# A change to a kernel

A Trainium2 kernel in raw Bass. Each change is traced through the code before it is run; then its result is given, and at the end why.

## The inputs

The reference program's inputs, by name, type and shape:

~~~text
L0_attn_x: float32 [16, 512, 128]
L0_attn_Wq: float32 [128, 128]
L0_attn_bq: float32 [128]
L0_attn_Wk: float32 [128, 128]
L0_attn_bk: float32 [128]
L0_attn_Wv: float32 [128, 128]
L0_attn_bv: float32 [128]
L0_attn_Wo: float32 [128, 128]
L0_attn_norm_w: float32 [8]
L0_ffn_in_proj_w: float32 [384, 128]
L0_ffn_in_proj_b: float32 [384]
L0_ffn_out_proj_w: float32 [128, 128]
L0_ffn_out_proj_b: float32 [128]
L0_ffn_ln1_g: float32 [128]
L0_ffn_ln1_b: float32 [128]
L0_ffn_ln2_g: float32 [128]
L0_ffn_ln2_b: float32 [128]
L0_ffn_wg: float32 [128, 8]
L0_ffn_w1: float32 [8, 128, 512]
L0_ffn_b1: float32 [8, 512]
L0_ffn_w2: float32 [8, 512, 128]
L0_ffn_b2: float32 [8, 128]
~~~

## The kernel

This version passes the check below. Parts that the changes do not touch are left out, as marked.

~~~python
from contextlib import ExitStack
import numpy as np
import concourse.bass as bass
from concourse import mybir
ALU = mybir.AluOpType
ACT = mybir.ActivationFunctionType
F32 = mybir.dt.float32
BF16 = mybir.dt.bfloat16
AX = mybir.AxisListType.X
P = 128
D = 128
LB, NS = 16, 512
# ... lines 13 to 20 left out
E, FF = 8, 512
# ... lines 22 to 30 left out
    def prev(self):
        return Batch(self.i, self.off - 1)
# ... lines 33 to 38 left out
class Signal:
    def __init__(self, sem, per):
        self.sem, self.per = sem, per
    def by(self, b, n=None):
        const = b.off * self.per + (self.per if n is None else n) + 1
# ... lines 44 to 121 left out
        squared = squared_attention_and_experts(nc, t, bank, everything)
        program(nc, lasting.enter_context(nc.Block()), prep, soft, squared)
def program(nc, block, prep, soft, squared):
    Turn, TURNS, AHEAD, LAST = squared.Turn, squared.TURNS, squared.AHEAD, squared.LAST
    two = range(2)
    b0 = Batch(0, 0)
# ... lines 128 to 130 left out
    def T(name):
        return Turn(b0, AHEAD, name)
# ... lines 133 to 162 left out
    def _(pe):
# ... lines 164 to 178 left out
        squared.pe_xT(b0, T("xT'"))
        soft.pe_step(s14)
        soft.v_s_banks_free(pe)
        for c in range(TT):
            squared.pe_qkv(b0, c, T(f"qkv'{c}"))
# ... lines 184 to 188 left out
        squared.pe_y1T(b0, T("y1T'"))
        squared.pe_logits(b0, T("lg'"))
        squared.pe_rank(b0, T("rank'"))
        soft.banks_free(pe)
        squared.scores_zeroed(pe)
        squared.pe_body(b0, TURNS)
        with pe.Fori(0, LASTB) as i:
            for o in (1, 2):
                squared.pe_body(Batch(i, o), TURNS)
        squared.pe_body(Batch(LASTB, 1), LAST)
    @block.scalar
    def _(act):
# ... lines 201 to 212 left out
        squared.act_xT(b0, T("xT'"))
# ... lines 214 to 222 left out
        squared.act_y1T(b0, T("y1T'"))
        squared.act_gate(b0)
        soft.memory_free(act)
        squared.act_body(b0, TURNS)
        with act.Fori(0, LASTB) as i:
            for o in (1, 2):
                squared.act_body(Batch(i, o), TURNS)
        squared.act_body(Batch(LASTB, 1), LAST)
    @block.gpsimd
    def _(pool):
# ... lines 233 to 244 left out
                soft.pool_step(Batch(i, o))
        s13, s14, s15, s16 = after_loop
        squared.pool_rstd(b0)
        soft.pool_step(s13)
        soft.pool_step(s14)
        soft.pool_step(s15)
        squared.pool_newton(b0)
        prep.tables_in(pool)
        squared.pool_cos(b0)
        soft.pool_step(s16)
        soft.memory_free(pool)
        squared.pool_body(b0, zero, before=False)
        with pool.Fori(0, LASTB) as i:
            for o in (1, 2):
                squared.pool_body(Batch(i, o), zero)
        last_b = Batch(LASTB, 1)
        squared.pool_body(last_b, zero, more=False)
        squared.pool_rstd2(last_b)
        squared.pool_gain(last_b)
    @block.vector
    def _(dve):
        prep.dve_zero()
        soft.zeros_in(dve)
        prep.first_in(dve)
        soft.dve_step(Batch(0, -3))
        prep.dve_column()
        soft.dve_step(Batch(0, -2))
        soft.dve_step(Batch(0, -1))
        prep.rest_in(dve)
        prep.dve_tables()
        prep.dve_experts()
        soft.dve_step(b0)
        with dve.Fori(0, IN_LOOP) as i:
            for o in (1, 2):
                soft.dve_step(Batch(i, o))
        s13, s14, s15, s16 = after_loop
        squared.dve_stats(b0)
        soft.dve_step(s13)
        squared.dve_xn(b0)
        soft.dve_step(s14)
        for c in range(TT):
            squared.dve_qkv(b0, c, T(f"qkv'{c}"))
        soft.dve_step(s15)
        squared.dve_ms(b0)
        prep.tables_in(dve)
        squared.dve_qn(b0)
        squared.dve_swap(b0)
        soft.dve_step(s16)
        squared.dve_rope(b0)
        squared.dve_qm(b0)
        squared.dve_zero_scores()
        squared.dve_gate(b0, T("lg'"))
        squared.dve_gate_sum(b0)
# ... lines 298 to 303 stand in the diff
                squared.dve_body(Batch(i, o), TURNS)
        last_b = Batch(LASTB, 1)
        squared.dve_body(last_b, LAST)
        squared.dve_ln2(last_b, Turn(last_b, LAST, "bias"))
        squared.dve_residual(last_b, Turn(last_b, LAST, "out"))
        squared.dve_norm2(last_b)
        squared.dve_out(last_b)
def preparation(nc, t, bank, m):
    opT, mexp, cpad, rope, nw, b2m, trig, b1T = (m[k] for k in ("opT", "mexp", "cpad", "rope", "nw", "b2m", "trig", "b1T"))
    pe, act, pool, dve = nc.tensor, nc.scalar, nc.gpsimd, nc.vector
    FC = FF // P
    sb, sem = m["sb"], m["sem"]
    w1T = sb("w1T", [P, E, FC, D])
    w2 = sb("w2", [P, E, FC, D])
    b1pad = sb("b1pad", [P, E, FC, TT * E])
    c32 = sb("c32", [TT * E, D])
    B_PB, B_C, B_M = bank[5], bank[5], bank[6:8]
    first_loaded, rest_loaded, experts_loaded = sem("first_loaded"), sem("rest_loaded"), sem("experts_loaded")
    b1pad_zeroed, rope_ready, b1pad_ready, pb_full, pb_ready = (
        sem(n) for n in ("b1pad_zeroed", "rope_ready", "b1pad_ready", "pb_full", "pb_ready"))
    m_full, m_read, c_full, c_ready, cpad_ready = (
        sem(n) for n in ("m_full", "m_read", "c_full", "c_ready", "cpad_ready"))
    early, *rest = m["loads"]
    rest += [(m["upper"][:], t["c_upper"]), (b2m[:], t["b2m"])]
    def act_loads():
        act.dma_start(*early).then_inc(first_loaded, 16)
        for to, src in rest:
            act.dma_start(to, src).then_inc(rest_loaded, 16)
        for e in range(0, E, 2):
            act.dma_start(w1T[:, e:e + 2], t["w1T"][:, e:e + 2]).then_inc(experts_loaded, 16)
            act.dma_start(w2[:, e:e + 2], t["w2"][:, e:e + 2]).then_inc(experts_loaded, 16)
    def first_in(eng):
        eng.wait_ge(first_loaded, 16)
    def rest_in(eng):
        eng.wait_ge(rest_loaded, 16 * len(rest))
    def pool_fill():
        nc.gpsimd.memset(m["mhalf"][:], -0.5)
        nc.gpsimd.memset(m["lneps"][:], LN_EPS)
        nc.gpsimd.memset(m["ones"][:], 1.0)
        nc.gpsimd.memset(m["eps"][:], RMS_EPS)
        nc.gpsimd.memset(m["carry"][:], 0.0)
    def pe_column():
        nc.tensor.matmul(B_PB[:, 0:1], opT[:], m["bcol"][:, 2:3], start=True, stop=True).then_inc(pb_full, 1)
    def dve_column():
        dve.wait_ge(pb_full, 1)
        nc.vector.tensor_tensor(m["pbcol"][:], B_PB[:, 0:1], m["bcol"][:, 3:4], ALU.add).then_inc(pb_ready, 1)
        dve.wait_ge(pb_ready, 1)
    def pe_experts():
        for e in range(E):
            if e % 2 == 0:
                pe.wait_ge(experts_loaded, 16 * E)
            if e >= 2:
# ... lines 356 to 392 left out
    phase = Phase()
    phase.act_loads = act_loads
    phase.first_in = first_in
    phase.rest_in = rest_in
    phase.pool_fill = pool_fill
    phase.pe_column = pe_column
    phase.dve_column = dve_column
    phase.pe_experts = pe_experts
    phase.dve_zero = dve_zero
    phase.dve_tables = dve_tables
    phase.dve_experts = dve_experts
    phase.tables_in = tables_in
    return phase
def softmax_attention(nc, t, bank, m):
# ... lines 407 to 421 left out
    xT = [sb(f"xT{i}", [P, TT * P]) for i in two]
# ... lines 423 to 447 left out
    s = {n: sig("a_" + n, per) for n, per in dict(
        stats=TT, mv=TT, veps=1, rstd=1, mr=1, nb=1, xn=TT, xT_full=1, xT=1, xb=1, q_full=1, q=1, k_full=1, k=HB, v_full=1, v=1,
# ... lines 450 to 466 left out
    def turn_x(b):
        pe.wait_ge(s["xn"].sem, s["xn"].by(b))
        pe.wait_ge(s["xT"].sem, s["xT"].by(b.prev()))
# ... lines 470 to 472 left out
    def project_qk(b):
        pe.wait_ge(s["xT"].sem, s["xT"].by(b))
        pe.wait_ge(s["q"].sem, s["q"].by(b.prev()))
        nc.tensor.matmul(B_Q[:], ipT[:, 0:D], xT[b.parity][:], start=True, stop=True).then_inc(s["q_full"].sem, 1)
        pe.wait_ge(s["k"].sem, s["k"].by(b.prev()))
        nc.tensor.matmul(B_K[:], ipT[:, D:2 * D], xT[b.parity][:], start=True, stop=True).then_inc(s["k_full"].sem, 1)
    def project_v(b):
        pe.wait_ge(s["v"].sem, s["v"].by(b.prev()))
        for c in range(TT):
            last = nc.tensor.matmul(B_V[:, c * D:(c + 1) * D], xT[b.parity][:, c * P:(c + 1) * P],
# ... lines 483 to 525 left out
    def copy_xT(b):
# ... lines 527 to 529 left out
        nc.scalar.activation(xT[b.parity][:], B_XT[:], ACT.Copy).then_inc(s["xT"].sem, 1)
    def copy_qk(b):
        act.wait_ge(s["q_full"].sem, s["q_full"].by(b))
        act.wait_ge(s["sc_full"].sem, s["sc_full"].by(b.prev()))
        nc.scalar.activation(qT[:], B_Q[:], ACT.Identity, bias=bcol[:, 0:1]).then_inc(s["q"].sem, 1)
        act.wait_ge(s["k_full"].sem, s["k_full"].by(b))
        for h in range(HB):
            r = slice(32 * h, 32 * h + 32)
            nc.scalar.activation(kTm[r, h, :], B_K[r, :], ACT.Identity, bias=bcol[r, 1:2]).then_inc(s["k"].sem, 1)
# ... lines 539 to 550 left out
    def norm(b):
        act.wait_ge(s["nb"].sem, s["nb"].by(b))
        act.wait_ge(s["xT_full"].sem, s["xT_full"].by(b.prev()))
        for c in range(TT):
            nc.scalar.activation(xn[:, c, :], xs[b.parity][:, c, :], ACT.Identity, bias=nb[:, c:c + 1],
                                 scale=rstd[:, c:c + 1]).then_inc(s["xn"].sem, 1)
    def norm1(b):
        act.wait_ge(s["nb1"].sem, s["nb1"].by(b))
        act.wait_ge(s["yg"].sem, s["yg"].by(b.prev()))
        for c in range(TT):
            nc.scalar.activation(yn[:, c, :], B_Y[b.parity][:, c * D:(c + 1) * D], ACT.Identity, bias=nb1[:, c:c + 1],
# ... lines 562 to 636 left out
    def copy_xb(b):
        dve.wait_ge(s["xT"].sem, s["xT"].by(b))
        dve.wait_ge(s["y_full"].sem, s["y_full"].by(b.next(-2)))
        nc.vector.tensor_scalar(xb[b.parity][:], xT[b.parity][:], pbcol[:], None, ALU.add).then_inc(s["xb"].sem, 1)
# ... lines 641 to 695 left out
    phase = Phase()
    phase.signals = [*s.values(), zeroed, *stored]
    phase.load = load
    phase.store = store
    phase.all_stored = all_stored
    phase.pe_step = pe_step
    phase.act_step = act_step
    phase.pool_step = pool_step
    phase.dve_step = dve_step
    phase.pool_zero = pool_zero
    phase.zeros_in = zeros_in
    phase.banks_free = banks_free
    phase.k_bank_free = k_bank_free
    phase.v_s_banks_free = v_s_banks_free
    phase.memory_free = memory_free
    return phase
def squared_attention_and_experts(nc, t, bank, m):
# ... lines 713 to 727 left out
    y1 = [sb(f"b_y1_{i}", [P, TT, D]) for i in two]
    y1T = [sb(f"y1T{i}", [P, TT * P]) for i in two]
    acc = [sb(f"acc{i}", [P, TT, D]) for i in two]
    z = sb("z", [P, TT, D])
    zg = sb("zg", [P, TT, D])
    zo = sb("zo", [P, TT, D])
    outs = [sb(f"outs{i}", [P, TT, D]) for i in two]
    sq = sb("sq", [P, TT, H2, DA])
    qn = sb("qn", [P, TT, H2, DA])
    t1 = sb("t1", [P, TT, H2, DA])
    t2 = sb("t2", [P, TT, H2, DA])
    qr = sb("qr", [P, TT, 2 * D])
    qT = sb("b_qT", [P, TT * P])
    qm = [sb(f"qm{i}", [P, GA, TT * P]) for i in two]
    qd = [sb(f"qd{i}", [P, TT, H2, DA + OFF - 1]) for i in two]
    vm = [sb(f"vm{i}", [P, TT, HA, 32]) for i in two]
    vrev = sb("vrev", [P, TT, D // 2])
    kg = [sb(f"kg{i}", [P, GA, TT * P]) for i in two]
    xs = [sb(f"b_xs{i}", [P, TT, D]) for i in two]
    stats, mv, rstd = sb("b_stats", [P, TT, 6]), sb("b_mv", [P, TT, 2]), sb("b_rstd", [P, TT])
    xn = sb("b_xn", [P, TT, D])
    res = [sb(f"res{i}", [P, TT, D]) for i in two]
    xT = sb("b_xT", [P, TT * P])
    qkv = [sb(f"qkv{i}", [P, TT, 3 * D]) for i in two]
    ms, lnv, r0, va, ra, rb, rc, rr = (sb(n, [P, TT, H2]) for n in ("ms", "lnv", "r0", "va", "ra", "rb", "rc", "rr"))
    zT = sb("zT", [P, TT * P])
    lg = sb("lg", [P, TT, E])
    top = sb("top", [P, TT])
    sh = sb("sh", [P, TT, E])
    ge = sb("ge", [P, TT, E])
    gs = sb("gs", [P, TT])
    gr = sb("gr", [P, TT])
    pick = sb("pick", [P, TT, E])
    best = sb("best", [P, TT])
    oh = sb("oh", [P, TT, E])
    ohb = sb("ohb", [P, TT, E], BF16)
    loc = sb("loc", [P, TT, E])
    keep = sb("keep", [P, TT, E])
    w = [sb(f"w{i}", [P, TT, E]) for i in two]
    wT = sb("wT", [TT * E, P])
    stats2, mv2, rstd2 = sb("stats2", [P, TT, 6]), sb("mv2", [P, TT, 2]), sb("rstd2", [P, TT])
    S_BANKS, G_BANKS, ST_A, ST_B, B_Z = bank[0:2], bank[2:5], bank[5], bank[6], bank[7]
    x_loaded = [sem(f"b_x_loaded{i}") for i in two]
    y_loaded = [sem(f"b_y_loaded{i}") for i in two]
    stored = [Signal(sem(f"b_stored{i}"), 0) for i in two]
    passed = sem("passed")
    zeroed = Signal(sem("b_zeroed"), 1)
    scores_zero = sem("scores_zero")
    alone = sem("b_alone")
    s = {n: Signal(sem("b_" + n), per) for n, per in dict(
        stats=TT, mv=TT, veps=1, rstd=1, xn=TT, xxn=1, res=1, xT=1, qkv=TT, qkv_used=1, vm=2 * TT, vrev=64, sq=1, ms=1, lnv=1, r0=1,
        va=1, ra=1, rb=1, rc=1, rr=1, qn=1, t1=TT, t2=2, qr=1, qd=2, qT=1, qm=GA, kg=GA, q_used=1,
        fk=TT - 1, fq=TT - 1, fqT=2 * (TT - 1), st_full=TT - 1, state=2 * (TT - 1),
# ... lines 781 to 788 stand in the diff
    MOVED = {"xT'": ("xT", 1, 1), "q'": ("qT", 1, 1), "k'": ("kg", GA, 1), "y1T'": ("y1T", 1, 1), "lg'": ("lg", 1, 1),
             "rank'": ("carry", 1, 1), "wT": ("wT", 1, 0), "bias": ("ym", 1, 0), "out": ("zo", 1, 0)}
    MOVED.update({f"qkv'{c}": ("qkv", c + 1, 1) for c in range(TT)})
    MOVED.update({f"fq{c}{h}": ("fqT", 2 * c - 1 + (h == "b"), 0) for c in range(1, TT) for h in "ab"})
    MOVED.update({f"y{c}{h}": ("acc", E * c + E // 2 * (1 + (h == "b")), 0) for c in range(TT) for h in "ab"})
    assert len(TURNS) % len(G_BANKS) == 0
    class Turn:
        def __init__(self, b, names, name):
            k = names.index(name)
            self.to = G_BANKS[k % len(G_BANKS)]
            if names is AHEAD:
                self.full = k + 1
            else:
                self.full = b.i * (2 * len(TURNS)) + b.off * len(TURNS) + len(AHEAD) + k + 1
            k -= len(G_BANKS)
            before, of = (names[k], b if names is not AHEAD else b.prev()) if k >= 0 else (TURNS[k], b.prev())
            signal, n, ahead = MOVED[before]
            self.prior = s[signal]
            self.moved = self.prior.by(of.next() if ahead else of, n)
    xv = x.rearrange("b (c p) d -> b p c d", p=P)
    yv = y1_dram.rearrange("b (c p) d -> b p c d", p=P)
    ov = out.rearrange("b (c p) d -> b p c d", p=P)
    LASTB = NB // 2 - 1
    def turn_strips(b):
        sp.wait_ge(s["qkv"].sem, s["qkv"].by(b))
        for r in range(P // ST):
            a, z = ST * r, P - ST * (r + 1)
            sp.dma_start(vrev[z:z + ST, :, :], qkv[b.parity][a:a + ST, :, 2 * D + D // 2:3 * D]).then_inc(s["vrev"].sem, 16)
    def load_x(b):
        if not (isinstance(b.i, int) and b.number < 2):
            sp.wait_ge(s["res"].sem, s["res"].by(b.prev().prev()))
        sp.dma_start(xs[b.parity][:], xv[b.number]).then_inc(x_loaded[b.parity], 16)
    def load_y1(b):
        if not (isinstance(b.i, int) and b.number < 2):
            sp.wait_ge(s["acc"].sem, s["acc"].by(b.prev().prev(), TT * E - E + 1))
        sp.dma_start(y1[b.parity][:], yv[b.number]).then_inc(y_loaded[b.parity], 16)
    def store(b):
        sp.wait_ge(s["outs"].sem, s["outs"].by(b))
        sp.dma_start(ov[b.number], outs[b.parity][:]).then_inc(stored[b.parity].sem, 16)
    def all_stored():
        for o in two:
            sp.wait_ge(stored[o].sem, 16 * (NB // 2) + 1)
    def pe_xT(b, turn):
        pe.wait_ge(s["xn"].sem, s["xn"].by(b))
        pe.wait_ge(turn.prior.sem, turn.moved)
        to = turn.to
        for c in range(TT):
            last = nc.tensor.transpose(to[:, c * P:(c + 1) * P], xn[:, c, :], ident[:])
        last.then_inc(passed, 1)
    def pe_qkv(b, c, turn):
        pe.wait_ge(s["xT"].sem, s["xT"].by(b))
        pe.wait_ge(turn.prior.sem, turn.moved)
        to = turn.to
        nc.tensor.matmul(to[:, 0:3 * D], xT[:, c * P:(c + 1) * P], wqkvT[:], start=True, stop=True).then_inc(passed, 1)
    def pe_turn_qk(b, which, turn):
        pe.wait_ge(s["qr"].sem, s["qr"].by(b))
        pe.wait_ge(turn.prior.sem, turn.moved)
        to = turn.to
        for c in range(TT):
            last = nc.tensor.transpose(to[:, c * P:(c + 1) * P], qr[:, c, which * D:(which + 1) * D], ident[:])
        last.then_inc(passed, 1)
    def pe_scores(b, c, half):
        pe.wait_ge(s["qm"].sem, s["qm"].by(b))
        pe.wait_ge(s["kg"].sem, s["kg"].by(b))
        for rev in two:
            g = half + 2 * rev
            n = c * GA + 2 * half + rev
            if n >= 2:
                pe.wait_ge(s["pat"].sem, s["pat"].by(b, n - 1))
            else:
                pe.wait_ge(s["pat"].sem, s["pat"].by(b.prev()))
            to = S_BANKS[rev][:].rearrange("p (j q) -> p j q", j=GA)
# ... lines 861 to 865 left out
    def pe_fq(b, c, turns):
        pe.wait_ge(s["fq"].sem, s["fq"].by(b, c))
        for k in range(FB):
            turn = turns[k // 4]
            if k % 4 == 0:
                pe.wait_ge(turn.prior.sem, turn.moved)
                to = turn.to
            last = nc.tensor.transpose(to[:, k % 4 * P:(k % 4 + 1) * P], fq[(c + 1) % 2][:].rearrange("p h o i -> p (h o i)")[:, k * P:(k + 1) * P], ident[:])
            if k in (3, FB - 1):
                last.then_inc(passed, 1)
    def pe_state(b, c):
# ... lines 877 to 881 left out
        for k in range(FB):
            to = ST_A[:, k * P:(k + 1) * P] if k < 4 else ST_B[:, 0:P]
            last = nc.tensor.matmul(to, fk[c % 2][:].rearrange("p h o i -> p (h o i)")[:, k * P:(k + 1) * P],
                                    qkv[b.parity][:, c, 2 * D:3 * D], start=(c == 0 and k in (0, 4)), stop=(c == TT - 2),
# ... lines 886 to 906 left out
        pe.wait_ge(s["z"].sem, s["z"].by(b))
        pe.wait_ge(turn.prior.sem, turn.moved)
        to = turn.to
        for c in range(TT):
            last = nc.tensor.matmul(to[:, c * D:(c + 1) * D], zT[:, c * P:(c + 1) * P], woT[:], start=True, stop=True)
        last.then_inc(passed, 1)
    def pe_y1T(b, turn):
        pe.wait_ge(y_loaded[b.parity], b.i * 16 + 16 * (b.off // 2 + 1))
        pe.wait_ge(turn.prior.sem, turn.moved)
        to = turn.to
        for c in range(TT):
            last = nc.tensor.transpose(to[:, c * P:(c + 1) * P], y1[b.parity][:, c, :], ident[:])
        last.then_inc(passed, 1)
    def pe_logits(b, turn):
        pe.wait_ge(s["y1T"].sem, s["y1T"].by(b))
        pe.wait_ge(turn.prior.sem, turn.moved)
        to = turn.to
        for c in range(TT):
            last = nc.tensor.matmul(to[:, c * E:(c + 1) * E], y1T[b.parity][:, c * P:(c + 1) * P], wg[:], start=True, stop=True)
        last.then_inc(passed, 1)
    def pe_rank(b, turn):
        pe.wait_ge(s["ohb"].sem, s["ohb"].by(b))
        pe.wait_ge(turn.prior.sem, turn.moved)
        to = turn.to
        o2 = ohb[:].rearrange("p c e -> p (c e)")
        nc.tensor.matmul(to[:, 0:TT * E], upper[:], o2, start=True, stop=False, skip_group_check=True)
        for d in range(1, TT):
            nc.tensor.matmul(to[:, d * E:TT * E], ones[:], o2[:, 0:(TT - d) * E], start=False, stop=False, skip_group_check=True)
        for c in range(TT):
            last = nc.tensor.matmul(to[:, TT * E:(TT + 1) * E], ones[:], o2[:, c * E:(c + 1) * E], start=False, stop=(c == TT - 1),
                                    skip_group_check=True)
        last.then_inc(passed, 1)
    def pe_wT(b, turn):
        pe.wait_ge(s["w"].sem, s["w"].by(b))
        pe.wait_ge(turn.prior.sem, turn.moved)
        to = turn.to
        nc.tensor.transpose(to[0:TT * E, 0:P], w[b.parity][:].rearrange("p c e -> p (c e)"), ident[:]).then_inc(passed, 1)
    def pe_expert(b, c, half, turn):
        pe.wait_ge(turn.prior.sem, turn.moved)
        to = turn.to
        nc.tensor.matmul(to[:], y1T[b.parity][:, c * P:(c + 1) * P], mexp[:, half * 512:(half + 1) * 512], start=True, stop=True)\
            .then_inc(passed, 1)
    def pe_bias(b, turn):
        pe.wait_ge(s["wT"].sem, s["wT"].by(b))
        pe.wait_ge(turn.prior.sem, turn.moved)
        to = turn.to
        for c in range(TT):
            last = nc.tensor.matmul(to[:, c * D:(c + 1) * D], wT[:], cpad[:, c, :], start=True, stop=True)
        last.then_inc(passed, 1)
    def pe_body(b, names):
        def T(name):
            return Turn(b, names, name)
# ... lines 959 to 966 stand in the diff
        pe_scores(b, 1, 0)
        pe_expert(b, 0, 0, T("y0a"))
        pe_values(b, 0)
        pe_expert(b, 0, 1, T("y0b"))
        pe_scores(b, 1, 1)
        if more:
            pe_qkv(n, 0, T("qkv'0"))
            pe_qkv(n, 1, T("qkv'1"))
            pe_y1T(n, T("y1T'"))
        pe_fq(b, 2, (T("fq2a"), T("fq2b")))
        pe_state(b, 1)
        pe_scores(b, 2, 0)
        pe_expert(b, 1, 0, T("y1a"))
        if more:
            pe_qkv(n, 2, T("qkv'2"))
        pe_values(b, 1)
# ... lines 983 to 1005 stand in the diff
    def act_xT(b, turn):
        act.wait_ge(passed, turn.full)
        src = turn.to
        act.wait_ge(s["qkv"].sem, s["qkv"].by(b.prev()))
        nc.scalar.activation(xT[:], src[:], ACT.Copy).then_inc(s["xT"].sem, 1)
    def act_vm(b):
        act.wait_ge(s["qkv"].sem, s["qkv"].by(b))
        act.wait_ge(s["vrev"].sem, s["vrev"].by(b))
        for c in range(TT):
            for rev in two:
                to = bass.AP(vm[b.parity], (c * HA + rev * HA // 2) * 32, [[TT * HA * 32, P], [GA * 32, GA // 2], [32 + DA, GA], [1, DA]])
                src = vrev[:, c, :] if rev else qkv[b.parity][:, c, 2 * D:2 * D + D // 2]
                nc.scalar.activation(to, src.rearrange("p (g j d) -> p g j d", g=GA // 2, j=GA), ACT.Copy).then_inc(s["vm"].sem, 1)
    def act_square_qk(b):
        act.wait_ge(s["qkv"].sem, s["qkv"].by(b))
        act.wait_ge(s["ms"].sem, s["ms"].by(b.prev()))
        nc.scalar.activation(sq[:].rearrange("p c h d -> p c (h d)"), qkv[b.parity][:, :, 0:2 * D], ACT.Square).then_inc(s["sq"].sem, 1)
    def act_rsqrt(b):
        act.wait_ge(s["ms"].sem, s["ms"].by(b))
        act.wait_ge(s["rr"].sem, s["rr"].by(b.prev()))
        nc.scalar.activation(lnv[:], ms[:], ACT.Ln, bias=eps[:], scale=1.0 / DA).then_inc(s["lnv"].sem, 1)
        act.wait_ge(s["lnv"].sem, s["lnv"].by(b))
        nc.scalar.activation(r0[:], lnv[:], ACT.Exp, scale=-0.5).then_inc(s["r0"].sem, 1)
    def act_double(b):
        act.wait_ge(s["qr"].sem, s["qr"].by(b))
        src = qr[:].rearrange("p c (h d) -> p (c h) d", d=DA)
        to = qd[b.parity][:].rearrange("p c h d -> p (c h) d")
        nc.scalar.activation(to[:, :, 0:DA], src, ACT.Copy).then_inc(s["qd"].sem, 1)
        nc.scalar.activation(to[:, :, DA:DA + OFF - 1], src[:, :, 0:OFF - 1], ACT.Copy).then_inc(s["qd"].sem, 1)
    def act_qT(b, turn):
        act.wait_ge(passed, turn.full)
        act.wait_ge(s["qm"].sem, s["qm"].by(b.prev()))
        nc.scalar.activation(qT[:], turn.to[:], ACT.Copy).then_inc(s["qT"].sem, 1)
    def act_kg(b, turn):
        act.wait_ge(passed, turn.full)
        src = turn.to
        for g in range(GA):
            r = slice(32 * g, 32 * g + 32)
            nc.scalar.activation(kg[b.parity][r, g, :], src[r, :], ACT.Copy).then_inc(s["kg"].sem, 1)
    def act_square(b, c, half):
        for rev in two:
            g = half + 2 * rev
            n = c * GA + 2 * half + rev
            act.wait_ge(s["s_full"].sem, s["s_full"].by(b, n + 1))
            if n % GA == 0 and c >= 2:
                act.wait_ge(s["z_full"].sem, s["z_full"].by(b, c - 1))
            elif n % GA == 0:
                act.wait_ge(s["z_full"].sem, s["z_full"].by(b.prev(), TT - 1 + c))
            nc.scalar.activation(pat[c % 2][:, g * GA:(g + 1) * GA, :].rearrange("p j q -> p (j q)"), S_BANKS[rev][:],
                                 ACT.Square, scale=1.0 / DA).then_inc(s["pat"].sem, 1)
    def act_fqT(b, c, turns):
        for k, turn in enumerate(turns):
            act.wait_ge(passed, turn.full)
            src = turn.to
            if c == 3:
                act.wait_ge(s["z_full"].sem, s["z_full"].by(b, c - 1))
            else:
                act.wait_ge(s["z_full"].sem, s["z_full"].by(b.prev()))
            wide = 4 if k == 0 else FB - 4
            nc.scalar.activation(fqT[(c + 1) % 2][:, 4 * k:4 * k + wide, :].rearrange("p k q -> p (k q)"), src[:, 0:wide * P],
                                 ACT.Copy).then_inc(s["fqT"].sem, 1)
    def act_zT(b, c):
        act.wait_ge(s["z_full"].sem, s["z_full"].by(b, c + 1))
        act.wait_ge(s["zo"].sem, s["zo"].by(b.prev()))
        nc.scalar.activation(zT[:, c * P:(c + 1) * P], B_Z[:, 0:P], ACT.Copy).then_inc(s["z"].sem, 1)
    def act_y1T(b, turn):
        act.wait_ge(passed, turn.full)
        src = turn.to
        act.wait_ge(s["acc"].sem, s["acc"].by(b.prev().prev()))
        nc.scalar.activation(y1T[b.parity][:], src[:], ACT.Copy).then_inc(s["y1T"].sem, 1)
    def act_gate(b):
        act.wait_ge(s["sh"].sem, s["sh"].by(b))
        act.wait_ge(s["gs"].sem, s["gs"].by(b.prev()))
        nc.scalar.activation(ge[:], sh[:], ACT.Exp).then_inc(s["ge"].sem, 1)
    def act_wT(b, turn):
        act.wait_ge(passed, turn.full)
        src = turn.to
        act.wait_ge(s["ym"].sem, s["ym"].by(b.prev()))
        nc.scalar.activation(wT[:], src[0:TT * E, 0:P], ACT.Copy).then_inc(s["wT"].sem, 1)
    def act_body(b, names):
        def T(name):
            return Turn(b, names, name)
# ... lines 1088 to 1095 stand in the diff
        act_zT(b, 0)
        act_square(b, 1, 1)
        if more:
            act_y1T(n, T("y1T'"))
        act_fqT(b, 2, (T("fq2a"), T("fq2b")))
        act_square(b, 2, 0)
        act_zT(b, 1)
        if more:
            act_square_qk(n)
        act_square(b, 2, 1)
        act_fqT(b, 3, (T("fq3a"), T("fq3b")))
        if more:
            act_rsqrt(n)
            act_gate(n)
        act_square(b, 3, 0)
        if more:
            act_vm(n)
        act_zT(b, 2)
        act_square(b, 3, 1)
        if more:
            act_double(n)
            act_qT(n, T("q'"))
            act_kg(n, T("k'"))
        act_zT(b, 3)
    def pool_mask(b, c, zero):
        for n in range(GA):
            pool.wait_ge(s["pat"].sem, s["pat"].by(b, GA * c + n + 1))
            pool.sem_inc(alone, 1)
            half, rev = n // 2, n % 2
            g = half + 2 * rev
            heads = pat[c % 2][:, g * GA:(g + 1) * GA, :]
            if rev:
                last = nc.gpsimd.tensor_tensor(heads, heads, revmask[:].unsqueeze(1).broadcast_to([P, GA, P]), ALU.mult)
            else:
                last = nc.gpsimd.affine_select(out=heads, in_=heads, compare_op=ALU.is_ge, fill=zero, base=0,
                                               pattern=[[0, GA], [1, P]], channel_multiplier=-1)
            last.then_inc(s["masked"].sem, 1)
    def pool_rstd(b):
        pool.wait_ge(s["mv"].sem, s["mv"].by(b))
        pool.wait_ge(s["xn"].sem, s["xn"].by(b.prev()))
        nc.gpsimd.tensor_tensor(rstd[:], mv[:, :, 1], lneps[:], ALU.add).then_inc(s["veps"].sem, 1)
        pool.wait_ge(s["veps"].sem, s["veps"].by(b))
        nc.gpsimd.tensor_tensor(rstd[:], rstd[:], mhalf[:], ALU.pow).then_inc(s["rstd"].sem, 1)
    def pool_newton(b):
        pool.wait_ge(s["ms"].sem, s["ms"].by(b))
        pool.sem_inc(alone, 1)
        nc.gpsimd.tensor_scalar(va[:], ms[:], 1.0 / DA, RMS_EPS, ALU.mult, ALU.add).then_inc(s["va"].sem, 1)
        pool.wait_ge(s["r0"].sem, s["r0"].by(b))
        nc.gpsimd.tensor_tensor(ra[:], r0[:], r0[:], ALU.mult).then_inc(s["ra"].sem, 1)
        pool.wait_ge(s["va"].sem, s["va"].by(b))
        pool.wait_ge(s["ra"].sem, s["ra"].by(b))
        nc.gpsimd.tensor_tensor(rb[:], ra[:], va[:], ALU.mult).then_inc(s["rb"].sem, 1)
# ... lines 1148 to 1168 left out
    def pool_body(b, zero, more=True, before=True):
        n, p = b.next(), b.prev()
        if more:
            pool_rstd(n)
        if before:
            pool_rstd2(p)
        pool_mask(b, 0, zero)
        if before:
# ... lines 1177 to 1179 left out
        if more:
# ... lines 1181 to 1204 left out
    def dve_xn(b):
        dve.wait_ge(s["rstd"].sem, s["rstd"].by(b))
        dve.wait_ge(s["xT"].sem, s["xT"].by(b.prev()))
# ... lines 1208 to 1218 left out
    def dve_qkv(b, c, turn):
# ... lines 1220 to 1224 left out
        nc.vector.tensor_tensor(qkv[b.parity][:, c, :], src[:, 0:3 * D], bqkv[:], ALU.add).then_inc(s["qkv"].sem, 1)
# ... lines 1226 to 1229 left out
    def dve_qn(b):
        dve.wait_ge(s["rr"].sem, s["rr"].by(b))
        dve.wait_ge(s["qr"].sem, s["qr"].by(b.prev()))
        nc.vector.tensor_tensor(qn[:], qkv[b.parity][:, :, 0:2 * D].rearrange("p c (h d) -> p c h d", d=DA),
# ... lines 1234 to 1258 left out
    def dve_fk(b, c):
        dve.wait_ge(s["qd"].sem, s["qd"].by(b))
        if c == 2:
            dve.wait_ge(s["st_full"].sem, s["st_full"].by(b, 1))
        else:
            dve.wait_ge(s["st_full"].sem, s["st_full"].by(b.prev()))
        features(fk[c % 2], b, c, 1).then_inc(s["fk"].sem, 1)
    def dve_fq(b, c):
        dve.wait_ge(s["qd"].sem, s["qd"].by(b))
        if c == 3:
            dve.wait_ge(s["fqT"].sem, s["fqT"].by(b, 2))
        else:
            dve.wait_ge(s["fqT"].sem, s["fqT"].by(b.prev()))
        features(fq[(c + 1) % 2], b, c, 0).then_inc(s["fq"].sem, 1)
# ... lines 1273 to 1281 left out
    def dve_gate(b, turn):
        dve.wait_ge(passed, turn.full)
        src = turn.to
        dve.wait_ge(s["sh"].sem, s["sh"].by(b.prev()))
        nc.vector.tensor_copy(lg[:].rearrange("p c e -> p (c e)"), src[:, 0:TT * E]).then_inc(s["lg"].sem, 1)
        dve.wait_ge(s["lg"].sem, s["lg"].by(b))
        nc.vector.tensor_reduce(top[:], lg[:], AX, ALU.max).then_inc(s["top"].sem, 1)
        dve.wait_ge(s["top"].sem, s["top"].by(b))
        dve.wait_ge(s["ge"].sem, s["ge"].by(b.prev()))
        nc.vector.tensor_tensor(sh[:], lg[:], top[:].unsqueeze(2).broadcast_to([P, TT, E]), ALU.subtract).then_inc(s["sh"].sem, 1)
        dve.wait_ge(s["sh"].sem, s["sh"].by(b))
        nc.vector.scalar_tensor_tensor(out=pick[:], in0=sh[:], scalar=0.0, in1=first[:].unsqueeze(1).broadcast_to([P, TT, E]),
                                       op0=ALU.is_equal, op1=ALU.mult).then_inc(s["pick"].sem, 1)
        dve.wait_ge(s["pick"].sem, s["pick"].by(b))
        nc.vector.tensor_reduce(best[:], pick[:], AX, ALU.max).then_inc(s["best"].sem, 1)
        dve.wait_ge(s["best"].sem, s["best"].by(b))
        nc.vector.tensor_tensor(oh[:], pick[:], best[:].unsqueeze(2).broadcast_to([P, TT, E]), ALU.is_equal).then_inc(s["oh"].sem, 1)
        dve.wait_ge(s["oh"].sem, s["oh"].by(b))
        nc.vector.tensor_copy(ohb[:], oh[:]).then_inc(s["ohb"].sem, 1)
# ... lines 1301 to 1312 left out
        nc.vector.scalar_tensor_tensor(out=keep[:], in0=loc[:], scalar=float(CAP), in1=oh[:], op0=ALU.is_lt, op1=ALU.mult).then_inc(s["keep"].sem, 1)
        dve.wait_ge(s["keep"].sem, s["keep"].by(b))
        dve.wait_ge(s["gr"].sem, s["gr"].by(b))
        dve.wait_ge(s["acc"].sem, s["acc"].by(b.prev().prev()))
        nc.vector.tensor_tensor(w[b.parity][:], keep[:], gr[:].unsqueeze(2).broadcast_to([P, TT, E]), ALU.mult).then_inc(s["w"].sem, 1)
    def dve_expert(b, c, half, turn):
        dve.wait_ge(passed, turn.full)
        src = turn.to
        dve.wait_ge(s["w"].sem, s["w"].by(b))
        for k in range(E // 2):
            e = half * (E // 2) + k
            if e:
                dve.wait_ge(s["acc"].sem, s["acc"].by(b, c * E + e))
            else:
                dve.wait_ge(s["z2"].sem, s["z2"].by(b.prev()))
            prior = y1[b.parity][:, c, :] if e == 0 else acc[(e + 1) % 2][:, c, :]
            nc.vector.scalar_tensor_tensor(out=acc[e % 2][:, c, :], in0=src[:, k * D:(k + 1) * D], scalar=w[b.parity][:, c, e:e + 1], in1=prior,
                                           op0=ALU.mult, op1=ALU.add).then_inc(s["acc"].sem, 1)
    def dve_ln2(b, turn):
        dve.wait_ge(passed, turn.full)
        src = turn.to
        dve.wait_ge(s["acc"].sem, s["acc"].by(b))
        nc.vector.tensor_tensor(acc[0][:], acc[1][:], src[:].rearrange("p (c d) -> p c d", c=TT), ALU.add).then_inc(s["ym"].sem, 1)
        dve.wait_ge(s["ym"].sem, s["ym"].by(b))
        for c in range(TT):
            nc.vector.bn_stats(stats2[:, c, :], acc[0][:, c, :]).then_inc(s["stats2"].sem, 1)
        dve.wait_ge(s["stats2"].sem, s["stats2"].by(b))
        dve.sem_inc(alone, 1)
        for c in range(TT):
            nc.vector.bn_aggr(mv2[:, c, :], stats2[:, c, :]).then_inc(s["mv2"].sem, 1)
    def dve_norm2(b):
        dve.wait_ge(s["rstd2"].sem, s["rstd2"].by(b))
        dve.wait_ge(s["zg"].sem, s["zg"].by(b.prev()))
        for c in range(TT):
            nc.vector.tensor_scalar(z[:, c, :], acc[0][:, c, :], mv2[:, c, 0:1], rstd2[:, c:c + 1], ALU.subtract, ALU.mult).then_inc(s["z2"].sem, 1)
    def dve_residual(b, turn):
        dve.wait_ge(passed, turn.full)
        dve.wait_ge(s["outs"].sem, s["outs"].by(b.prev()))
        nc.vector.tensor_tensor(zo[:], turn.to[:].rearrange("p (c d) -> p c d", c=TT), res[b.parity][:], ALU.add).then_inc(s["zo"].sem, 1)
    def dve_out(b):
        dve.wait_ge(s["zg"].sem, s["zg"].by(b))
        dve.wait_ge(s["zo"].sem, s["zo"].by(b))
        done = b.i * 16 + 16 * (b.off // 2)
        if not isinstance(b.i, int) or done > 0:
            dve.wait_ge(stored[b.parity].sem, done + 1)
        nc.vector.tensor_tensor(outs[b.parity][:], zg[:], zo[:], ALU.add).then_inc(s["outs"].sem, 1)
    def dve_body(b, names, before=True):
        def T(name):
            return Turn(b, names, name)
        n, p, more = b.next(), b.prev(), names is TURNS
        if more:
            dve_stats(n)
# ... lines 1365 to 1372 stand in the diff
            dve_norm2(p)
        dve_state(b, 0)
        dve_fk(b, 1)
        dve_expert(b, 0, 0, T("y0a"))
        dve_fq(b, 2)
        if before:
            dve_out(p)
        dve_expert(b, 0, 1, T("y0b"))
        if more:
            dve_qkv(n, 0, T("qkv'0"))
            dve_qkv(n, 1, T("qkv'1"))
            dve_res(n)
        dve_state(b, 1)
        dve_expert(b, 1, 0, T("y1a"))
        if more:
            dve_qkv(n, 2, T("qkv'2"))
            dve_qkv(n, 3, T("qkv'3"))
        dve_fk(b, 2)
# ... lines 1391 to 1399 stand in the diff
            dve_swap(n)
# ... lines 1401 to 1414 stand in the diff
    phase.turn_strips = turn_strips
    phase.dve_zero_scores = dve_zero_scores
    phase.scores_zeroed = scores_zeroed
    phase.load_y1 = load_y1
    phase.store = store
    phase.all_stored = all_stored
    phase.pe_xT = pe_xT
    phase.pe_qkv = pe_qkv
    phase.pe_turn_qk = pe_turn_qk
    phase.pe_y1T = pe_y1T
    phase.pe_logits = pe_logits
    phase.pe_rank = pe_rank
    phase.pe_body = pe_body
    phase.act_xT = act_xT
    phase.act_vm = act_vm
    phase.act_square_qk = act_square_qk
    phase.act_rsqrt = act_rsqrt
    phase.act_double = act_double
    phase.act_qT = act_qT
    phase.act_kg = act_kg
    phase.act_y1T = act_y1T
    phase.act_gate = act_gate
    phase.act_body = act_body
    phase.pool_rstd = pool_rstd
    phase.pool_newton = pool_newton
    phase.pool_cos = pool_cos
    phase.pool_rstd2 = pool_rstd2
    phase.pool_gain = pool_gain
    phase.pool_body = pool_body
    phase.pool_zero = pool_zero
    phase.zeros_in = zeros_in
    phase.dve_stats = dve_stats
    phase.dve_xn = dve_xn
    phase.dve_res = dve_res
    phase.dve_qkv = dve_qkv
    phase.dve_ms = dve_ms
    phase.dve_qn = dve_qn
    phase.dve_swap = dve_swap
    phase.dve_rope = dve_rope
    phase.dve_qm = dve_qm
    phase.dve_gate = dve_gate
    phase.dve_gate_sum = dve_gate_sum
    phase.dve_rank = dve_rank
    phase.dve_ln2 = dve_ln2
# ... lines 1459 to 1464 stand in the diff
    phase.AHEAD = AHEAD
    phase.LAST = LAST
    return phase
def constants():
    pos = np.arange(NS, dtype=np.float32)
    inv = np.float32(1.0) / np.float32(10000.0) ** (np.arange(0, DA, 2, dtype=np.float32) / np.float32(DA))
    ang = np.outer(pos, inv.astype(np.float32)).astype(np.float32)
    ang = np.concatenate([ang, ang], -1)
    cos, sin = np.cos(ang), np.sin(ang)
    sin[:, 0::2] *= -1
    trig = np.stack([cos, sin]).reshape(2, TT, P, DA).transpose(2, 0, 1, 3)
    row, col = np.arange(P)[:, None], np.arange(P)[None, :]
    f = np.arange(FB * P)
    weight = np.array([1, 2, 2, 2, 1], np.float32)[(f // DA) % OFF] / DA ** 2
    featw = (f[:, None] // (OFF * DA) == col // DA) * weight[:, None]
    return {
        "ident": np.eye(P, dtype=np.float32),
        "trig": np.ascontiguousarray(trig, dtype=np.float32),
        "featw": np.ascontiguousarray(featw.reshape(FB, P, P).transpose(1, 0, 2), dtype=np.float32),
        "jmask": (row // DA % GA == np.arange(GA)[None, :]).astype(np.float32),
        "revmask": (P - ST - row // ST * ST + row % ST <= col).astype(np.float32),
        "blockmask": np.where(row // LB % 2 == np.arange(32)[None, :] // LB, 0.0, NEG).astype(np.float32),
        "upper": (row < col).astype(mybir.dt.np(BF16)),
        "first": np.broadcast_to(E - np.arange(E), (P, E)).astype(np.float32).copy(),
    }
_INS = ["attn_x", "attn_Wq", "attn_bq", "attn_Wk", "attn_bk", "attn_Wv", "attn_bv", "attn_Wo", "attn_norm_w",
        "ffn_in_proj_w", "ffn_in_proj_b", "ffn_out_proj_w", "ffn_out_proj_b", "ffn_ln1_g", "ffn_ln1_b",
        "ffn_ln2_g", "ffn_ln2_b", "ffn_wg", "ffn_w1", "ffn_b1", "ffn_w2", "ffn_b2"]
def laid_out(inputs):
    g = {n.split("_", 1)[1]: np.asarray(inputs["L0_" + n]) for n in _INS}
    fc = FF // P
    arrays = {
        "x": g["x"], "b2m": np.concatenate([np.tile(g["b2"], (TT, 1)), np.arange(TT * E)[:, None] // E == np.arange(TT)[None, :]], 1),
        "w1T": g["w1"].reshape(E, D, fc, P).transpose(3, 0, 2, 1), "w2": g["w2"].reshape(E, fc, P, D).transpose(2, 0, 1, 3),
    }
    parts = {
        "wqkvT": np.concatenate([g["Wq"].T, g["Wk"].T, g["Wv"].T], 1), "woT": g["Wo"].T,
        "ipT": g["in_proj_w"].T, "opT": g["out_proj_w"].T, "bcol": np.concatenate([g["in_proj_b"], g["out_proj_b"]]).reshape(4, P).T,
        "wg": g["wg"], "b1T": g["b1"].reshape(E, fc, P).transpose(2, 0, 1),
        "ln": np.concatenate([g["ln1_g"], g["ln1_b"], g["ln2_g"], g["ln2_b"]]), "bqkv": np.concatenate([g["bq"], g["bk"], g["bv"]]),
        "norm_w": g["norm_w"],
    }
    fixed = constants()
    arrays["c_upper"] = fixed.pop("upper")
    parts.update(fixed)
    for pack, rows in PACKS.items():
        if pack == "wide":
            arrays["pack_" + pack] = np.concatenate([parts[n] for n, _ in rows])
        else:
            arrays["pack_" + pack] = np.concatenate([parts[n].reshape(P, -1) for n, _ in rows], 1)
    return {n: np.ascontiguousarray(a) for n, a in arrays.items()}
SCRATCH = (("y1", (LB, NS, D)),)
# ... lines 1517 to 1528 left out
~~~

## The check

Each version is built for the chip and then run in the instruction-level simulator with its race detector on. The run must end, and the outputs must be finite and agree with the reference within bounds. A version can fail by a data race, a semaphore race, a deadlock, NaN or inf, wrong values, a read of memory that it has not written, or a refusal by the build. The simulator fills memory that was never written with NaN and refuses most reads of bytes that still belong to an earlier tile. The race detector takes semaphore waits and drains, with what follows from them, as order. Queue order serves between TensorE's matmuls and transposes, except in the row-tile case below; on another engine it does not order a compute instruction's write after an earlier compute instruction's read, whatever the distance. It also counts as data races, when nothing orders them, two engines on one PSUM bank and 32-partition quadrant, reads included; two matmuls from different row tiles of one tiling mode into one bank and quadrant; and two Pool instructions in which different Q7 cores both read or both write the same 16 partitions, the cores being counted from each operand's start partition. A wait on an engine's compute instruction covers its earlier compute instructions. Most reads of SBUF or PSUM bytes last written under another tensor's name are refused, padding included.

## Change 1, to the kernel above

~~~diff
--- before.py
+++ after.py
@@ -298,6 +298,8 @@
         squared.dve_rank(b0, T("rank'"))
         squared.dve_res(b0)
         soft.memory_free(dve)
+        squared.dve_fq(b0, 1)
+        squared.dve_fk(b0, 0)
         squared.dve_body(b0, TURNS, before=False)
         with dve.Fori(0, LASTB) as i:
             for o in (1, 2):
@@ -781,8 +783,8 @@
         s_full=HA, pat=HA, masked=HA, z_full=TT, z=TT, y1T=1, lg=1, top=1, sh=1, ge=1, gs=1, gr=1,
         pick=1, best=1, oh=1, ohb=1, loc=1, keep=1, w=1, carry=1, wT=1, acc=TT * E, ym=1,
         stats2=TT, mv2=TT, veps2=1, rstd2=1, z2=TT, zg=1, zo=1, outs=1).items()}
-    TURNS = ["wT", "fq1a", "fq1b", "xT'", "y0a", "y0b", "qkv'0", "qkv'1", "y1T'", "fq2a", "fq2b", "y1a", "qkv'2", "qkv'3", "y1b",
-             "lg'", "fq3a", "fq3b", "y2a", "y2b", "rank'", "y3a", "q'", "k'", "y3b", "bias", "out"]
+    TURNS = ["wT", "fq1a", "fq1b", "xT'", "y0a", "y0b", "qkv'0", "qkv'1", "y1T'", "fq2a", "fq2b", "y1a", "qkv'2", "qkv'3", "lg'",
+             "fq3a", "fq3b", "y1b", "y2a", "y2b", "rank'", "y3a", "q'", "y3b", "k'", "bias", "out"]
     AHEAD = ["xT'", "qkv'0", "qkv'1", "qkv'2", "qkv'3", "q'", "k'", "y1T'", "lg'", "rank'"]
     assert sorted(AHEAD) == sorted(n for n in TURNS if "'" in n)
     LAST = [n for n in TURNS if "'" not in n]
@@ -959,8 +961,8 @@
         n, more = b.next(), names is TURNS
         pe_scores(b, 0, 0)
         pe_wT(b, T("wT"))
+        pe_fq(b, 1, (T("fq1a"), T("fq1b")))
         pe_scores(b, 0, 1)
-        pe_fq(b, 1, (T("fq1a"), T("fq1b")))
         pe_state(b, 0)
         if more:
             pe_xT(n, T("xT'"))
@@ -983,23 +985,24 @@
         if more:
             pe_qkv(n, 3, T("qkv'3"))
         pe_scores(b, 2, 1)
-        pe_expert(b, 1, 1, T("y1b"))
         if more:
             pe_logits(n, T("lg'"))
         pe_fq(b, 3, (T("fq3a"), T("fq3b")))
+        pe_expert(b, 1, 1, T("y1b"))
         pe_state(b, 2)
         pe_scores(b, 3, 0)
         pe_expert(b, 2, 0, T("y2a"))
         pe_values(b, 2)
+        pe_expert(b, 2, 1, T("y2b"))
         pe_scores(b, 3, 1)
-        pe_expert(b, 2, 1, T("y2b"))
         if more:
             pe_rank(n, T("rank'"))
         pe_expert(b, 3, 0, T("y3a"))
         if more:
             pe_turn_qk(n, 0, T("q'"))
+        pe_expert(b, 3, 1, T("y3b"))
+        if more:
             pe_turn_qk(n, 1, T("k'"))
-        pe_expert(b, 3, 1, T("y3b"))
         pe_values(b, 3)
         pe_bias(b, T("bias"))
         pe_out(b, T("out"))
@@ -1088,8 +1091,8 @@
         n, more = b.next(), names is TURNS
         act_square(b, 0, 0)
         act_wT(b, T("wT"))
+        act_fqT(b, 1, (T("fq1a"), T("fq1b")))
         act_square(b, 0, 1)
-        act_fqT(b, 1, (T("fq1a"), T("fq1b")))
         if more:
             act_xT(n, T("xT'"))
         act_square(b, 1, 0)
@@ -1365,8 +1368,6 @@
         if before:
             dve_ln2(p, Turn(p, TURNS, "bias"))
             dve_residual(p, Turn(p, TURNS, "out"))
-        dve_fq(b, 1)
-        dve_fk(b, 0)
         if more:
             dve_xn(n)
         if before:
@@ -1391,9 +1392,8 @@
         dve_fq(b, 3)
         if more:
             dve_ms(n)
+            dve_gate(n, T("lg'"))
         dve_expert(b, 1, 1, T("y1b"))
-        if more:
-            dve_gate(n, T("lg'"))
         dve_state(b, 2)
         if more:
             dve_qn(n)
@@ -1401,14 +1401,17 @@
         dve_expert(b, 2, 0, T("y2a"))
         if more:
             dve_gate_sum(n)
+        dve_expert(b, 2, 1, T("y2b"))
+        if more:
             dve_rope(n)
-        dve_expert(b, 2, 1, T("y2b"))
-        if more:
             dve_rank(n, T("rank'"))
         dve_expert(b, 3, 0, T("y3a"))
         if more:
             dve_qm(n)
         dve_expert(b, 3, 1, T("y3b"))
+        if more:
+            dve_fq(n, 1)
+            dve_fk(n, 0)
     phase = Phase()
     phase.signals = [*s.values(), zeroed, *stored]
     phase.load_x = load_x
@@ -1459,6 +1462,8 @@
     phase.dve_residual = dve_residual
     phase.dve_norm2 = dve_norm2
     phase.dve_out = dve_out
+    phase.dve_fq = dve_fq
+    phase.dve_fk = dve_fk
     phase.dve_body = dve_body
     phase.Turn = Turn
     phase.TURNS = TURNS
~~~

### Trace

1. Hunks in order.
 - Hunk 1: `squared.dve_fq(b0, 1)` and `squared.dve_fk(b0, 0)` enter the vector prologue after `soft.memory_free(dve)`. They touch fq[0], fk[0], qd[0] and semaphores qd, fqT, st_full, fq, fk.
 - Hunk 2: TURNS is reordered. "y1b" goes after "fq3b", and "k'" goes after "y3b". This changes bank assignment over G_BANKS (banks 2 to 4), the `full` counts on `passed`, and the `prior` waits.
 - Hunk 3: on PE, `pe_fq(b, 1, ...)` goes before `pe_scores(b, 0, 1)`.
 - Hunk 4: on PE, y1b goes after fq3, y2b before scores(3,1), and y3b before k'.
 - Hunk 5: on ACT, `act_fqT(b, 1, ...)` goes before `act_square(b, 0, 1)`.
 - Hunk 6: the vector body loses fq1 and fk0 near its head.
 - Hunk 7: `dve_gate(n)` goes before y1b.
 - Hunk 8: y2b goes before `dve_rope(n)`, and `dve_fq(n, 1)`, `dve_fk(n, 0)` are added at the tail under `more`.
 - Hunk 9: two exports on phase.

2. Hunk 1, the operands. `dve_fq(b0, 1)` waits `s["qd"].by(b0)` = 0 + 2 + 1 = 3, and `fqT.by(b0.prev())` = -6 + 6 + 1 = 1. `dve_fk(b0, 0)` waits `st_full.by(b0.prev())` = -3 + 3 + 1 = 1. The `+ 1` in `by` implies that the signals start at 1, so the two prev waits open at once. qd of b0 comes from `act_double(b0)`, which lies in ACT lines that are left out (214 to 222). The body only doubles `n`, so b0 must be doubled there. Writes to fq[0] and fk[0] come after `soft.memory_free(dve)`, as they did before.

3. Hunk 2, does the list match PE issue order? The PE order after the change is: wT, fq1a, fq1b, xT', y0a, y0b, qkv'0, qkv'1, y1T', fq2a, fq2b, y1a, qkv'2, qkv'3, lg', fq3a, fq3b, y1b, y2a, y2b, rank', y3a, q', y3b, k', bias, out. TURNS reads the same, 27 names, and 27 % 3 = 0 keeps the assert. The `passed` counts therefore name the right matmul. In LAST the order is wT, fq1a, fq1b, y0a, y0b, fq2a, fq2b, y1a, fq3a, fq3b, y1b, y2a, y2b, y3a, y3b, bias, out, which agrees too.

4. Hunk 2, the `prior` of a turn, for names in the middle. "fq3a" is index 15, bank G_BANKS[0]. Its prior is index 12, "qkv'2", with `qkv.by(n, 3)`, which was index 12 before as well. "y3b" is index 23, prior index 20, "rank'", which is `carry` of n. "bias" is index 25, prior index 22, "q'". "out" is index 26, prior "y3b", `acc.by(b, 32)`. Each is read by an engine that gets its input from an earlier turn. For "y3b", `carry` follows dve_rank(n), which sits before `dve_expert(b, 3, 0)`; that order is consistent.

5. Hunk 2, the first three names of a list. After `k -= len(G_BANKS)`, k is -3, -2 or -1, and the code takes `(TURNS[k], b.prev())`. The last three of TURNS were "y3b", "bias", "out"; now they are "k'", "bias", "out". For names[0], TURNS[-3] is now "k'", and `MOVED["k'"]` = ("kg", GA, 1). Here `ahead` is 1, so `self.moved = self.prior.by(of.next() if ahead else of, n)` takes of.next() = b.prev().next() = b.
 For the body of b, wT then waits for kg of b. `act_kg(b)` ran in the body of b.prev(), so that is proper in the steady state: index 24 (bank 0) is read by ACT before wT of b writes bank 0.

6. The same rule for the AHEAD list. Does it still open at the start? `T("xT'")` in `program` is `Turn(b0, AHEAD, "xT'")`. There `names.index` = 0, the bank is G_BANKS[0], and full = 1. Then k = -3, which is below 0, so before = TURNS[-3] = "k'" and of = Batch(0, -1). `ahead` is 1, so of.next() is Batch(0, 0). The wait value is const = 0 * 4 + 4 + 1 = 5 on b_kg (per = GA; S_BANKS is viewed with j=GA over 512 columns of 128, so GA = 4).
 Before the change the entry was "y3b": `acc.by(Batch(0,-1), 32)` = -32 + 32 + 1 = 1, open from the start. The new threshold needs four increments past the initial 1.

7. Who raises b_kg? The printed code increments it only in `act_kg`: `nc.scalar.activation(kg[b.parity][r, g, :], ...).then_inc(s["kg"].sem, 1)`, four times per batch. Its first line is `act.wait_ge(passed, turn.full)`. For b0, "k'" in AHEAD is index 6, so full = 7. `passed` reaches 7 only after PE has issued xT', qkv'0 to qkv'3, q' and k' of b0.
 PE issues `squared.pe_xT(b0, T("xT'"))` first. Its line `pe.wait_ge(turn.prior.sem, turn.moved)` is kg >= 5, and it stands before the transposes and before `last.then_inc(passed, 1)`. So PE holds at passed = 0, kg waits for passed = 7, and passed waits for kg. This is a closed cycle.

8. Can anything else break the cycle? The remaining AHEAD names with negative k are "qkv'0" ("bias": `ym.by(b0.prev(), 1)` = 1) and "qkv'1" ("out": zo, likewise 1), both open. They sit behind the stuck PE wait. ACT stops at `act_xT(b0)` on passed >= 1, PE never reaches `soft.pe_step(s14)`, and the vector engine stalls in turn. A higher initial value of b_kg would be needed, and `by(b.prev())` style waits elsewhere rely on 1, the value for no work done.

9. Remaining hunks, briefly. Tail `dve_fq(n, 1)` waits `fqT.by(b)`, raised by `act_fqT(b, 3)`, and fq[0] was last read by pe_fq(b, 3). `dve_fk(n, 0)` waits `st_full.by(b)`, from pe_state(b, 2). qd of n comes from `act_double(n)`, which follows `act_square(b, 3, 1)` and needs only PE scores and the earlier qr. The body order closes on its own. In hunk 5, fq1 is computed one body ahead, so `act_fqT(b, 1)` has its input early.

10. Weighing. The one fault found is certain on every schedule and stands in the prologue, before any reordered body work runs. PE stops at the first squared-phase transpose, waiting for kg >= 5, which only a later PE turn can enable. The forecast is a deadlock, ahead of any race in the bodies, since those are not reached.

Verdict before the run: it deadlocks (chance of passing: 3 in 100).

### Result

The version deadlocked.

~~~text
DeadlockException: Deadlock detected!
simulate(): machine quiescent with 13 timeline(s) still parked — deadlock:
  Core 0: PE waits for ACT, ACT waits for PE.
  The program has branches, so an instruction said to be still to come may never run.
  Core 0: PE is stuck at I-750 (Matmult, kernel.py:838): b_kg (Sem194) is 1 and must be >= 5. ACT I-2569 (Activation, kernel.py:1047) would add 1, but comes 34 instructions after I-2522, where ACT is stuck; 15 more instructions would add to it.
  Core 0: ACT is stuck at I-2522 (EventSemaphore, just before kernel.py:1013): passed (Sem162) is 0 and must be >= 1. PE I-753 (Matmult, kernel.py:838) would add 1, but comes 3 instructions after I-750, where PE is stuck; 107 more instructions would add to it.
  Core 0: DVE is stuck at I-4119 (EventSemaphore, just before kernel.py:655): a_sc_full (Sem122) is 16 and must be >= 17. PE I-772 (Matmult, kernel.py:494) would add 1, but comes 20 instructions after I-750, where PE is stuck.
  Core 0: PL is stuck at I-3326 (EventSemaphore, just before kernel.py:593): a_mv1 (Sem135) is 53 and must be >= 57. DVE I-4133 (BNStatsAggregate, kernel.py:651) would add 1, but comes 10 instructions after I-4119, where DVE is stuck; 11 more instructions 
~~~

## Trying a fix

Steps 6 and 7 found it: PE's b_kg is 1 and needs 5, while ACT's `passed` is 0 and needs 1. A repair must leave an AHEAD turn without predecessor open, so `of.next()` is skipped only there; `wT` keeps its needed wait.

~~~diff
--- before.py
+++ after.py
@@ -807,5 +807,5 @@
             signal, n, ahead = MOVED[before]
             self.prior = s[signal]
-            self.moved = self.prior.by(of.next() if ahead else of, n)
+            self.moved = self.prior.by(of.next() if ahead and (k >= 0 or names is not AHEAD) else of, n)
     xv = x.rearrange("b (c p) d -> b p c d", p=P)
     yv = y1_dram.rearrange("b (c p) d -> b p c d", p=P)
~~~

The first threshold becomes -4 + 4 + 1 = 1, so `pe_xT(b0)` starts as it did before the change. Later AHEAD turns and all body turns keep their thresholds, and `wT` still waits for kg. The risk is a second fault in the reordered bodies, which have not run yet, above all at left-out waits. The printed turn order, bank reuse and the tail `dve_fq` and `dve_fk` close when traced, so a pass is likely. Chance of passing: 85 in 100.

The patched version passed the check.

The pass confirms that this cycle was what stopped the prologue and that the reordered bodies run under the check (not run on a chip). The patch cures the fault and gives up nothing of the change. No hunk was tested alone. The try calls the wait of `wT` "needed". Order does not rest on it, since `pe_scores(b, 0, 0)` stands before `pe_wT` and already waits `s["kg"].by(b)`.

## Why change 1 failed

`Turn` takes the predecessors of a list's first three names from the end of `TURNS`, also for AHEAD, whose first turns have none. A threshold there is open only if it names work of an earlier batch. The same lines stood in the passing kernel, where the tail entry "y3b" has `ahead` 0. A chip would hang too (not run): the Trainium skill's page on debugging hangs names an unsatisfiable set of semaphore waits as a usual cause.

The trace in hindsight. Steps 6 and 7 decided it, and both hold. Step 2 rested on left-out lines for the doubling of b0. Step 9 is false where it says that `act_double(n)` "needs only PE scores and the earlier qr": ACT runs `act_vm(n)` before it, which waits for `vrev`, raised by the DMAs of `turn_strips`, and `act_zT(b, 2)`, which waits for `z_full`. The producer of qr is left out. The patched version keeps those bodies and passed, so the check found no fault in them; the failing run never reached them.

To carry over. When a rotation list is reordered and its head takes predecessors from its tail, recompute the wait thresholds of the very first turns. An entry flagged as belonging to the next batch can make the first turn wait for a result that itself depends on that turn.
